# Rebalancing the last two quads' tail: carries, residuals, normalisation and stores across the SP, ACT, Vector and Pool queues

A Trainium2 kernel in raw Bass, reviewed for correctness before it was run.

## The reference

~~~python
import numpy as np
import jax
import jax.numpy as jnp
def _softmax(x, axis=-1):
    return jax.nn.softmax(x, axis=axis)
def _gelu(x):
    return jax.nn.gelu(x, approximate=True)
def _silu(x):
    return jax.nn.silu(x)
def _sigmoid(x):
    return jax.nn.sigmoid(x)
def _layernorm(x, axis=-1, eps=1e-5):
    m = jnp.mean(x, axis=axis, keepdims=True)
    v = jnp.var(x, axis=axis, keepdims=True)
    return (x - m) / jnp.sqrt(v + eps)
def _scatter_add(tgt, idx, src, axis=0):
    return tgt.at[idx].add(src)
def _segment_sum(src, seg, n):
    return jax.ops.segment_sum(src, seg, n)
kernel_name = 'mk_adj_resnorm_d2_adj_512_904aca'
def setup_inputs(seed: int = 0):
    np.random.seed(seed)
    _w = jnp.asarray
    def _rec_inputs():
        import jax
        import jax.numpy as jnp
        _gk = jax.random.key(seed)
        x = -0.0002928 + 1 * jax.random.normal(jax.random.fold_in(_gk, 1), (128, 128, 512), jnp.float32)
        _a = jax.random.bernoulli(jax.random.fold_in(_gk, 2), 0.0625, (128, 128))
        _a = jnp.logical_or(_a, jnp.swapaxes(_a, -1, -2))
        _a = jnp.logical_or(_a, jnp.eye(128, dtype=bool))
        _af = _a.astype(jnp.float32)
        adj = _af
        return x, adj
    x, adj = _rec_inputs()
    def _L0_gnn_setup():
        import jax, jax.numpy as jnp
        import numpy as np
        B, N, D, H = (4, 2048, 512, 8)
        HD = D // H
        key = jax.random.key(seed)
        ks = jax.random.split(key, 10)
        x = jax.random.normal(ks[0], (B, N, D), dtype=jnp.float32)
        adj = (jax.random.uniform(ks[1], (N, N)) < 0.1).astype(jnp.float32)
        s = 1.0 / np.sqrt(D)
        Wq = jax.random.normal(ks[2], (D, D), dtype=jnp.float32) * s
        Wk = jax.random.normal(ks[3], (D, D), dtype=jnp.float32) * s
        Wv = jax.random.normal(ks[4], (D, D), dtype=jnp.float32) * s
        Wo = jax.random.normal(ks[5], (D, D), dtype=jnp.float32) * s
        bq = jnp.zeros((D,), jnp.float32)
        bk = jnp.zeros((D,), jnp.float32)
        bv = jnp.zeros((D,), jnp.float32)
        bo = jnp.zeros((D,), jnp.float32)
        return {'x': x, 'adj': adj, 'Wq': Wq, 'bq': bq, 'Wk': Wk, 'bk': bk, 'Wv': Wv, 'bv': bv, 'Wo': Wo, 'bo': bo}
    _L0_gnn_all = _L0_gnn_setup()
    _L0_gnn_in = {k: v for k, v in _L0_gnn_all.items() if k in ('Wq', 'bq', 'Wk', 'bk', 'Wv', 'bv', 'Wo', 'bo', )}
    del _L0_gnn_all
    def _L1_gnn_setup():
        import jax, jax.numpy as jnp
        import numpy as np
        B, N, D = (4, 2048, 512)
        H, HD = (8, 64)
        key = jax.random.key(seed)
        ks = jax.random.split(key, 6)
        x = jax.random.normal(ks[0], (B, N, D), dtype=jnp.float32)
        adj = (jax.random.uniform(ks[1], (N, N)) < 0.1).astype(jnp.float32)
        adj = jnp.maximum(adj, jnp.eye(N, dtype=jnp.float32))
        s = 0.02
        Wq = jax.random.normal(ks[2], (D, H * HD), dtype=jnp.float32) * s
        Wk = jax.random.normal(ks[3], (D, H * HD), dtype=jnp.float32) * s
        Wv = jax.random.normal(ks[4], (D, H * HD), dtype=jnp.float32) * s
        bq = jnp.zeros((H * HD,), dtype=jnp.float32)
        bk = jnp.zeros((H * HD,), dtype=jnp.float32)
        bv = jnp.zeros((H * HD,), dtype=jnp.float32)
        return {'x': x, 'adj': adj, 'Wq': Wq, 'bq': bq, 'Wk': Wk, 'bk': bk, 'Wv': Wv, 'bv': bv}
    _L1_gnn_all = _L1_gnn_setup()
    _L1_gnn_in = {k: v for k, v in _L1_gnn_all.items() if k in ('Wq', 'bq', 'Wk', 'bk', 'Wv', 'bv', )}
    del _L1_gnn_all
    return {
        "x": x,
        "adj": adj,
        "L0_gnn_Wq": _L0_gnn_in["Wq"],
        "L0_gnn_bq": _L0_gnn_in["bq"],
        "L0_gnn_Wk": _L0_gnn_in["Wk"],
        "L0_gnn_bk": _L0_gnn_in["bk"],
        "L0_gnn_Wv": _L0_gnn_in["Wv"],
        "L0_gnn_bv": _L0_gnn_in["bv"],
        "L0_gnn_Wo": _L0_gnn_in["Wo"],
        "L0_gnn_bo": _L0_gnn_in["bo"],
        "L1_gnn_Wq": _L1_gnn_in["Wq"],
        "L1_gnn_bq": _L1_gnn_in["bq"],
        "L1_gnn_Wk": _L1_gnn_in["Wk"],
        "L1_gnn_bk": _L1_gnn_in["bk"],
        "L1_gnn_Wv": _L1_gnn_in["Wv"],
        "L1_gnn_bv": _L1_gnn_in["bv"],
    }
def reference(x, adj, L0_gnn_Wq, L0_gnn_bq, L0_gnn_Wk, L0_gnn_bk, L0_gnn_Wv, L0_gnn_bv, L0_gnn_Wo, L0_gnn_bo, L1_gnn_Wq, L1_gnn_bq, L1_gnn_Wk, L1_gnn_bk, L1_gnn_Wv, L1_gnn_bv):
    import jax
    import jax.numpy as jnp
    def _L0_gnn_ref(x, adj, Wq, bq, Wk, bk, Wv, bv, Wo, bo):
        import jax, jax.numpy as jnp
        import numpy as np
        B, N, D, H = (4, 2048, 512, 8)
        HD = D // H
        b, n, d = x.shape
        q = (x @ Wq + bq).reshape(b, n, H, HD)
        k = (x @ Wk + bk).reshape(b, n, H, HD)
        v = (x @ Wv + bv).reshape(b, n, H, HD)
        scores = jnp.einsum('bqhd,bkhd->bhqk', q, k) / jnp.sqrt(jnp.float32(HD))
        scores = scores + (1.0 - adj)[None, None, :, :] * -1000000000.0
        attn = jax.nn.softmax(scores, axis=-1)
        out = jnp.einsum('bhqk,bkhd->bqhd', attn, v).reshape(b, n, d)
        return out @ Wo + bo
    def _L1_gnn_ref(x, adj, Wq, bq, Wk, bk, Wv, bv):
        import jax, jax.numpy as jnp
        import numpy as np
        B, N, D = (4, 2048, 512)
        H, HD = (8, 64)
        b, n, _ = x.shape
        q = (x @ Wq + bq).reshape(b, n, H, HD)
        k = (x @ Wk + bk).reshape(b, n, H, HD)
        v = (x @ Wv + bv).reshape(b, n, H, HD)
        scores = jnp.einsum('bihd,bjhd->bhij', q, k) / jnp.sqrt(jnp.float32(HD))
        mask = jnp.where(adj == 0, jnp.float32(-1000000000.0), jnp.float32(0.0))
        scores = scores + mask[None, None, :, :]
        weights = jax.nn.softmax(scores, axis=-1)
        out = jnp.einsum('bhij,bjhd->bihd', weights, v)
        return out.reshape(b, n, H * HD)
    x = _layernorm(x + _L0_gnn_ref(x, adj, L0_gnn_Wq, L0_gnn_bq, L0_gnn_Wk, L0_gnn_bk, L0_gnn_Wv, L0_gnn_bv, L0_gnn_Wo, L0_gnn_bo), axis=-1)
    x = _layernorm(x + _L1_gnn_ref(x, adj, L1_gnn_Wq, L1_gnn_bq, L1_gnn_Wk, L1_gnn_bk, L1_gnn_Wv, L1_gnn_bv), axis=-1)
    return x
_drawn_inputs = setup_inputs
def setup_inputs(seed=0):
    import zlib
    import numpy as np
    out = dict(_drawn_inputs(seed))
    spreads = {'L0_gnn_bq': (0.0, 0.276),
     'L0_gnn_bk': (0.0, 0.8),
     'L0_gnn_bv': (0.0, 0.1),
     'L0_gnn_bo': (0.0, 0.1),
     'L1_gnn_bq': (0.0, 0.8),
     'L1_gnn_bk': (0.0, 0.8),
     'L1_gnn_bv': (0.0, 0.1)}
    factors = {}
    for name, (base, spread) in spreads.items():
        noise = np.random.default_rng([zlib.crc32(name.encode()), seed]).standard_normal(out[name].shape)
        drawn = base * np.exp(spread * noise) if base else spread * noise
        out[name] = jnp.asarray(drawn.astype(out[name].dtype))
    for name, factor in factors.items():
        out[name] = (out[name] * factor).astype(out[name].dtype)
    return out
~~~

## The kernel before

This version passed the check below.

Parts that the change does not touch are left out, as marked.

~~~python
from contextlib import ExitStack
import concourse.bass as bass
from concourse import mybir
F32 = mybir.dt.float32
F32R = mybir.dt.float32r
ALU = mybir.AluOpType
ACT = mybir.ActivationFunctionType
P = 128
NODES = 128
D = 512
H = 8
HD = D // H
NC = D // P
QB = 4
T = QB * NODES
SCALE = 1.0 / 8.0
EPS = 1e-5
SQ = 32
BLK = P // SQ
MASKED = -1000000000.0
BIG = 3.0e38
FIRST = ["k0", "q0", "v0", "o0"]
SECOND = ["k1", "q1", "v1"]
assert HD * 2 == P and NC * 2 == H and QB * NODES == 512
def adj_resnorm_kernel(nc, x_tok, x_feat, adj, wts, biases, out):
    G = x_feat.shape[0]
    with ExitStack() as ctx:
        def sb(name, shape, dt=F32):
            return ctx.enter_context(nc.sbuf_tensor(name, shape, dt))
        def sem(name):
            return ctx.enter_context(nc.semaphore(name))
        x1_tok = nc.dram_tensor("x1_tok", (G, QB, NODES, D), F32, kind="Internal").ap()
        x1_feat = nc.dram_tensor("x1_feat", (G, QB, P, BLK, NC * SQ), F32, kind="Internal").ap()
        w_next = {n: nc.dram_tensor(f"w_next_{n}", (D, D), F32, kind="Internal").ap() for n in SECOND}
# ... lines 35 to 63 left out
        stats = [norm[:, b, 0:6] for b in range(QB)]
        mean_var = [norm[:, b, 6:8] for b in range(QB)]
        var_eps = [norm[:, b, 8:9] for b in range(QB)]
        rstd = [norm[:, b, 9:10] for b in range(QB)]
        minus_half = sb("minus_half", [P, 1])
        first_raw = x_raw + x1_bias
        landing = [t[:].rearrange("p a b c -> p (a b c)") for t in prob] + \
                  [t[:].rearrange("p a b -> p (a b)") for t in prob_t]
        ring = [ctx.enter_context(nc.psum_tensor(f"ring{i}", [P, 512], F32)) for i in range(8)]
        K_BANK = [7, 4, 5, 6]
        V_BANK = [7, 4, 5, 6]
# ... lines 75 to 94 left out
        k_done = sem("k_done")
        q_done = sem("q_done")
        v_done = sem("v_done")
        k_set = sem("k_set")
        q_set = sem("q_set")
        v_set = sem("v_set")
        score_done = sem("score_done")
        masked_set = sem("masked_set")
        exp_set = sem("exp_set")
        inv_set = sem("inv_set")
        norm_set = sem("norm_set")
        turned_set = sem("turned_set")
        prob_t_in = [sem(f"prob_t_in{b}") for b in range(QB)]
        att_done = sem("att_done")
        at_hi_set = sem("at_hi_set")
        at_lo_set = sem("at_lo_set")
        wo_done = sem("wo_done")
        at1_blocks_set = sem("at1_blocks_set")
        at1_in = [sem(f"at1_in{b}") for b in range(QB)]
        sum_set = sem("sum_set")
        sum_pool = sem("sum_pool")
        stats_set = sem("stats_set")
        mean_set = sem("mean_set")
        eps_set = sem("eps_set")
        rstd_set = sem("rstd_set")
        ln_set = sem("ln_set")
        x1_turned_set = sem("x1_turned_set")
        x1_bias_set = sem("x1_bias_set")
        x1_feat_out = [sem(f"x1_feat_out{i}") for i in range(2)]
        x1_tok_out = [sem(f"x1_tok_out{i}") for i in range(2)]
        y_out = [sem(f"y_out{b}") for b in range(QB)]
        X_BEFORE = -2
        LAST = 2 * G - 1
        N0 = QB * G
        def need(eng, semaphore, value):
            if not isinstance(value, int) or value > 0:
                eng.wait_ge(semaphore, value)
        def half(t, h):
            return t[:, 2 * h:2 * h + 2, :].rearrange("p c n -> p (c n)")
        def columns(t, h):
            return t[:, :, 2 * P * h:2 * P * (h + 1)]
        def key_landing(h):
            return landing[h].rearrange("p (c n) -> p c n", c=NC)
        def features(t, b):
            return t[:, :, b * NODES:(b + 1) * NODES].rearrange("p c (r t) -> p r c t", r=BLK)
        def raw_view(t):
            return t[:].rearrange("p (r c t) -> p r c t", r=BLK, c=NC)
        def layer_of(quad):
            return quad // G if 0 <= quad < 2 * G else None
        def v_of(quad, b):
            return v_first[quad % 2] if b == 0 else v_other[b - 1]
        END_VALUES = {(LAST - 1, 1): 7, (LAST - 1, 2): 0, (LAST - 1, 3): 1,
                      (LAST, 0): 6, (LAST, 1): 7, (LAST, 2): 1, (LAST, 3): 6}
        END_ATTENTION = {(LAST - 1, 0): 2, (LAST - 1, 1): 3, (LAST - 1, 2): 4, (LAST - 1, 3): 5,
                         (LAST, 0): 0, (LAST, 1): 2, (LAST, 2): 3, (LAST, 3): 4}
        def key_bank(s, m):
            return 4 + m if s == LAST else K_BANK[m]
        def value_bank(s, b):
            return END_VALUES.get((s, b), V_BANK[b])
# ... lines 154 to 157 left out
        def by_head(t):
            return t.rearrange("p n (e c q) -> p e c n q", e=2, c=NC)
        def raw_of(quad, b):
            return x1[b - 2] if quad >= G + 3 and b >= 2 else x_raw[b % 2]
        def blocks1(a, b):
            return (x_raw + x1)[b] if a == LAST else (x1_bias + x1_turned)[b]
        def res_of(a, b):
            return k_all[:, b, :] if a == LAST else x_res[b][:]
        def turned_of(a, b):
            if a == LAST and b >= 2:
                return prob[b - 2][:].rearrange("p a c n -> p (a c n)").rearrange("p (n k) -> p n k", n=BLK)
            return turned[b % 2][:]
        def attention_turned(a, b):
            rows = q_all[:, b, :] if a == LAST else at_lo[b][:].rearrange("p c n -> p (c n)").bitcast(F32)
            return rows.rearrange("p (r c f) -> p r c f", r=BLK, c=NC)
        def carry_attention(eng, a, b):
            if a == LAST:
                eng.wait_ge(score_done, 2 * QB * (LAST + 1))
            else:
                eng.wait_ge(sum_set, QB * a + b - 3)
            eng.wait_ge(at1_blocks_set, QB * (a - G) + b + 1)
            for n in range(BLK):
                eng.dma_start(attention_turned(a, b)[:, n].rearrange("p c f -> p (c f)"),
                              blocks1(a, b)[n * SQ:(n + 1) * SQ].rearrange("p (n k) -> p n k", n=BLK)
                              ).then_inc(at1_in[b], 16)
        def store_y(eng, a, b):
            eng.wait_ge(ln_set, QB * a + b + 1)
            eng.dma_start(out[a - G, b], blocks1(a, b)[:]).then_inc(y_out[b], 16)
        block = ctx.enter_context(nc.Block())
        @block.sync
        def _(sp):
            def load_weight(n, h, to, landed):
                sp.dma_start(to.rearrange("p (c n) -> p c n", c=2),
                             wts[n].rearrange("(c p) n -> p c n", p=P)[:, 2 * h:2 * h + 2, :]).then_inc(landed, 16)
            def load_next(n, h):
                sp.dma_start(w_lo[n[0]][:, 2 * h:2 * h + 2, :].bitcast(F32),
                             w_next[n].rearrange("(c p) n -> p c n", p=P)[:, 2 * h:2 * h + 2, :]
                             ).then_inc(w_next_in[n][h], 16)
            def load_raw(s, b, layer):
                if layer == 0:
                    src = x_feat[s, b]
                else:
                    src = x1_feat[s - G, b].rearrange("p r k -> p (r k)")
                    sp.wait_ge(x1_feat_out[b % 2], 64 * (2 * (s - G) + b // 2 + 1))
                if s <= G + 2 or s == G + 3 and b < 2:
                    if s == 1 and b == 0:
                        sp.wait_ge(x_lo_set, 1)
                    elif s == 1 and b == 1:
                        sp.wait_ge(x_lo_first, 1)
                    else:
                        sp.wait_ge(x_lo_set, X_BEFORE + QB * s + b - 1)
                elif s == G + 3:
                    sp.wait_ge(x1_turned_set, N0)
                    sp.wait_ge(x1_bias_set, N0)
                else:
                    sp.wait_ge(x_lo_set, X_BEFORE + QB * s + b - 3)
                sp.dma_start(raw_of(s, b)[:], src).then_inc(raw_in[b], 16)
            def load_res(a, b):
                if a == LAST:
                    sp.wait_ge(score_done, 2 * QB * (LAST + 1))
                else:
                    need(sp, ln_set, QB * a + b - 3)
                if a < G:
                    src = x_tok[a, b]
                else:
                    src = x1_tok[a - G, b]
                    sp.wait_ge(x1_tok_out[b % 2], 16 * (2 * (a - G) + b // 2 + 1))
                sp.dma_start(res_of(a, b), src).then_inc(x_in[b], 16)
            def turn_probs(a, b):
                need(sp, att_done, QB * a + b - 3)
                sp.wait_ge(turned_set, 2 * (QB * a + b) + 2)
                for n in range(BLK):
# ... lines 230 to 239 left out
            def finished(f, b):
                if layer_of(f) == 0:
                    store_x1(f, b)
                else:
                    store_y(sp, f, b)
                if f + 1 < LAST:
                    load_res(f + 1, b)
            def step(s):
                a, f = s - 1, s - 2
                la, lf, nxt = layer_of(a), layer_of(f), layer_of(s + 1)
                early = 4 if s + 1 >= G + 3 else 2
                if nxt is not None:
                    for b in range(early):
# ... lines 253 to 256 left out
                    finished(f, 0)
                    finished(f, 1)
                if la is not None:
                    turn_probs(a, 3)
                if nxt is not None:
                    for b in range(early, QB):
                        load_raw(s + 1, b, nxt)
                if lf is not None:
                    finished(f, 2)
                    finished(f, 3)
                if s == G - 1:
                    sp.wait_ge(w_next_out, 16 * 3)
                    sp.wait_ge(k_done, NC * G)
                    for h in range(2):
                        load_next("k1", h)
                if s == G - 1:
                    sp.wait_ge(q_done, NC * G)
                    for h in range(2):
                        load_next("q1", h)
                if s == 0:
                    for n in SECOND:
                        sp.dma_start(w_next[n], wts[n]).then_inc(w_next_out, 16)
                if s == LAST:
                    for b in range(QB):
                        load_res(LAST, b)
                    turn_probs(LAST, 0)
                    carry_attention(sp, a, 0)
                    turn_probs(LAST, 1)
                    turn_probs(LAST, 2)
                    turn_probs(LAST, 3)
                    carry_attention(sp, LAST, 0)
                    carry_attention(sp, LAST, 1)
                    store_y(sp, a, 1)
                    carry_attention(sp, LAST, 3)
                    store_y(sp, a, 3)
                    store_y(sp, LAST, 0)
                    store_y(sp, LAST, 2)
                    return
                if la == 1:
                    carry_attention(sp, a, 0)
                    carry_attention(sp, a, 1)
                turn_probs(s, 0)
                if la == 1:
                    carry_attention(sp, a, 2)
                    carry_attention(sp, a, 3)
                turn_probs(s, 1)
                if s == G - 1:
                    sp.wait_ge(v_done, QB * G)
                    for h in range(2):
                        load_next("v1", h)
            def load_key_columns(h):
                sp.dma_start(key_landing(h), columns(wts["k0"].rearrange("(c p) n -> p c n", p=P), h)).then_inc(w_in[h], 16)
            sp.dma_start(first_raw[0][:], x_feat[0, 0]).then_inc(raw_in[0], 16)
            sp.dma_start(first_raw[1][:], x_feat[0, 1]).then_inc(raw_in[1], 16)
            load_key_columns(0)
            sp.dma_start(first_raw[2][:], x_feat[0, 2]).then_inc(raw_in[2], 16)
            sp.dma_start(first_raw[3][:], x_feat[0, 3]).then_inc(raw_in[3], 16)
            load_key_columns(1)
            for tile, n in ((bk_col[0], "bk0"), (bq_col[0], "bq0")):
                sp.dma_start(tile[:], biases[n + "_col"]).then_inc(cols_in, 16)
            load_weight("q0", 0, landing[2], w_in[2])
# ... lines 318 to 334 left out
        def _(pe):
            def feature_unit(bank, slot, par, m, done):
                cols = slice(m * P, m * P + P)
                for c in range(NC):
                    parts = [(w_hi[slot], xt_hi[par]), (w_hi[slot], xt_lo[par]), (w_lo[slot], xt_hi[par])]
                    for n, (wp, xp) in enumerate(parts):
                        last = pe.matmul(ring[bank][:], wp[:, c, cols], xp[:, c, :],
                                         start=(c == 0 and n == 0), stop=(c == NC - 1 and n == 2))
                last.then_inc(done, 1)
            def token_unit(bank, hi, lo, slot, done):
                for c in range(NC):
                    parts = [(hi(c), w_hi[slot]), (hi(c), w_lo[slot]), (lo(c), w_hi[slot])]
                    for n, (xp, wp) in enumerate(parts):
                        last = pe.matmul(ring[bank][:], xp, wp[:, c, :],
                                         start=(c == 0 and n == 0), stop=(c == NC - 1 and n == 2))
                last.then_inc(done, 1)
            def keys(s, m):
# ... lines 352 to 380 left out
            def step(s):
# ... lines 382 to 384 left out
                if lp is not None:
# ... lines 386 to 393 left out
                    for m in range(NC):
                        if m == 0:
                            need(pe, masked_set, 2 * QB * s)
                        else:
                            need(pe, v_set, QB * a + m + 1)
                        if first and m % 2 == 0:
                            pe.wait_ge(w_hi_set, m // 2 + 1)
                            pe.wait_ge(w_lo_set, m // 2 + 1)
                        keys(s, m)
                    if first or turn:
                        pe.wait_ge(w_hi_set, 4 if first else 12)
                        pe.wait_ge(w_lo_set, 4 if first else 12)
                    for m in range(NC):
                        if s == 1:
                            pe.wait_ge(bo_set, 1)
                        if layer_of(s - 2) == 0:
                            pe.wait_ge(sum_set, QB * (s - 2) + m + 1)
                        elif layer_of(s - 2) == 1:
                            pe.wait_ge(at1_blocks_set, QB * (s - 2 - G) + m + 1)
                        queries(s, m)
                    if first or turn:
                        pe.wait_ge(w_hi_set, 6 if first else 14)
                        pe.wait_ge(w_lo_set, 6 if first else 14)
                    pe.wait_ge(k_set, NC * s + NC)
                    values(s, 0)
# ... lines 419 to 487 left out
        def _(act):
# ... lines 489 to 501 left out
            def keys_out(s, m):
                act.wait_ge(k_done, NC * s + m + 1)
                need(act, score_done, 2 * QB * s)
                act.activation(k_all[:, m, :].rearrange("p (b j n) -> p b n j", b=QB, n=SQ),
                               ring[key_bank(s, m)][:].rearrange("p (b n j) -> p b n j", b=QB, j=BLK),
                               ACT.Identity, bias=bk_col[layer_of(s)][:, m:m + 1]).then_inc(k_set, 1)
            def queries_out(s, m):
                act.wait_ge(q_done, NC * s + m + 1)
                need(act, score_done, 2 * QB * s)
                act.activation(q_all[:, m, :], ring[m][:], ACT.Identity, bias=bq_col[layer_of(s)][:, m:m + 1]
                               ).then_inc(q_set, 1)
            def values_out(s, b):
                act.wait_ge(v_done, QB * s + b + 1)
                need(act, att_done, QB * (s - 1) + b + 1 if b > 0 else QB * (s - 2) + 1)
                act.activation(v_of(s, b)[:], ring[value_bank(s, b)][:], ACT.Copy).then_inc(v_set, 1)
            def exps(a, b):
# ... lines 518 to 524 left out
            def attention_high(a, b):
                act.wait_ge(att_done, QB * a + b + 1)
                need(act, wo_done, QB * a + b - 3)
                act.activation(at_hi[b][:].rearrange("p c n -> p (c n)"), ring[b][:], ACT.Copy
                               ).then_inc(at_hi_set, 1)
            def step(s):
                a = s - 1
                lp, la = layer_of(s), layer_of(a)
                if lp is not None:
                    for m in range(NC):
                        keys_out(s, m)
                        if s == 0 and m == 1:
                            first_high(4)
                            first_high(5)
                    for m in range(NC):
                        queries_out(s, m)
                        if s == 0 and m < 2:
                            first_high(6 + m)
                    if s == 0:
                        act.wait_ge(small_in, 16 * 5)
                    values_out(s, 0)
                    exps(s, 0)
                    exps(s, 1)
# ... lines 548 to 551 left out
                if s < LAST - 1:
                    values_out(s, 1)
                    values_out(s, 2)
                exps(s, 3)
                if s < LAST - 1:
                    values_out(s, 3)
                if s == G - 1:
                    for i in range(6):
                        second_high(i)
            first_x_high(1)
            key_high(0)
            first_x_high(3)
            key_high(1)
            first_high(2)
            first_high(3)
            act.wait_ge(cols_in, 16 * 2)
            def last_step():
                a = LAST - 1
                for m in range(NC):
                    keys_out(LAST, m)
                for m in range(NC):
                    queries_out(LAST, m)
                values_out(a, 1)
                exps(LAST, 0)
                exps(LAST, 1)
                values_out(a, 2)
                values_out(a, 3)
                exps(LAST, 2)
                exps(LAST, 3)
                values_out(LAST, 0)
                carry_attention(act, a, 1)
                values_out(LAST, 1)
                carry_attention(act, a, 2)
                values_out(LAST, 2)
                carry_attention(act, a, 3)
                values_out(LAST, 3)
                store_y(act, a, 0)
                carry_attention(act, LAST, 2)
                store_y(act, a, 2)
                store_y(act, LAST, 1)
                store_y(act, LAST, 3)
            for s in range(LAST):
                step(s)
            last_step()
        @block.vector
        def _(dve):
            def first_low(i):
                n = FIRST[i // 2][0]
                dve.wait_ge(w_hi_set, i + 1)
                dve.tensor_tensor(half(w_lo[n], i % 2), landing[i], half(w_hi[n], i % 2).bitcast(F32), ALU.subtract
                                  ).then_inc(w_lo_set, 1)
            def key_low(h):
                dve.wait_ge(w_hi_set, h + 1)
                dve.tensor_tensor(columns(w_lo["k"], h), key_landing(h), columns(w_hi["k"], h).bitcast(F32), ALU.subtract
                                  ).then_inc(w_lo_set, 1)
            def first_x_low(b):
                dve.wait_ge(x_hi_act, (b + 1) // 2)
                dve.tensor_tensor(features(xt_lo[0], b), raw_view(first_raw[b]), features(xt_hi[0], b).bitcast(F32),
                                  ALU.subtract).then_inc(x_lo_first, 1)
            def second_low(i):
                n = SECOND[i // 2][0]
                dve.wait_ge(w_hi_set, 9 + i)
                dve.tensor_tensor(half(w_lo[n], i % 2), half(w_lo[n], i % 2).bitcast(F32),
                                  half(w_hi[n], i % 2).bitcast(F32), ALU.subtract).then_inc(w_lo_set, 1)
            def x_high(s, b, raw):
                need(dve, v_done, QB * s - QB)
                dve.wait_ge(raw_in[b], 16 * (s + 1))
                dve.tensor_copy(features(xt_hi[s % 2], b), raw_view(raw)).then_inc(x_hi_set, 1)
            def constants():
                dve.wait_ge(small_in, 16 * 5)
                dve.tensor_scalar(mask[0][:], mask[0][:], -1.0, 1.0, ALU.mult, ALU.add).then_inc(mask_step, 1)
                dve.wait_ge(mask_step, 1)
                dve.tensor_scalar(mask[0][:], mask[0][:], MASKED / SCALE, None, ALU.mult).then_inc(mask_step, 1)
                dve.tensor_scalar(mask[1][:], mask[1][:], 0.0, MASKED / SCALE, ALU.is_equal, ALU.mult
                                  ).then_inc(mask_step, 1)
                dve.wait_ge(mask_step, 3)
                wide = bv0_col[:].unsqueeze(2).to_broadcast([P, NC, NODES])
                dve.tensor_copy(at_hi[0][:], wide).then_inc(bv_split, 1)
                dve.wait_ge(bv_split, 1)
                dve.tensor_tensor(at_lo[0][:], wide, at_hi[0][:].bitcast(F32), ALU.subtract).then_inc(bv_split, 1)
            def add_bias_product():
                dve.wait_ge(bv_wo_done, 1)
# ... lines 634 to 636 left out
            def mask_scores(s, b, layer):
                need(dve, turned_set, 2 * (QB * s + b) - 6)
                for i in range(2):
                    dve.wait_ge(score_done, 2 * (QB * s + b) + i + 1)
# ... lines 641 to 649 left out
            def turn_blocks(a, b):
                if a == LAST and b >= 2:
                    dve.wait_ge(turned_set, 2 * (QB * a + b) - 2)
                elif b >= 2:
                    dve.wait_ge(prob_t_in[b - 2], 64 * (a + 1))
                else:
                    need(dve, prob_t_in[b + 2], 64 * a)
                for i in range(2):
                    dve.wait_ge(norm_set, 2 * (QB * a + b) + i + 1)
                    dve.transpose(by_head(turned_of(a, b))[:, i],
                                  prob[b][:, i].rearrange("p h (n k) -> p h n k", k=SQ)).then_inc(turned_set, 1)
            def attention_low(a, b):
                dve.wait_ge(at_hi_set, QB * a + b + 1)
                dve.tensor_tensor(at_lo[b][:].rearrange("p c n -> p (c n)"), ring[b][:],
                                  at_hi[b][:].rearrange("p c n -> p (c n)").bitcast(F32), ALU.subtract
                                  ).then_inc(at_lo_set, 1)
            def residual0(a, b):
                dve.wait_ge(wo_done, QB * a + b + 1)
                dve.wait_ge(x_res_set, QB * a + b + 1)
                dve.tensor_tensor(x_res[b][:], ring[b][:], x_res[b][:], ALU.add).then_inc(sum_set, 1)
            def turn_attention(a, b):
                dve.wait_ge(att_done, QB * a + b + 1)
                if a == LAST:
# ... lines 673 to 675 left out
                elif b < 2:
                    dve.wait_ge(x1_tok_out[b], 16 * 2 * G)
                else:
                    dve.wait_ge(x1_feat_out[b - 2], 64 * 2 * G)
                dve.transpose(blocks1(a, b)[:].rearrange("p (n c f) -> p c n f", n=BLK, c=NC),
                              ring[att_bank(a, b)][:].rearrange("p (c q n) -> p c n q", c=NC, n=BLK)).then_inc(at1_blocks_set, 1)
            def residual1(a, b):
                dve.wait_ge(at1_in[b], 64 * (a - G + 1))
                dve.wait_ge(x_in[b], 16 * (a + 1))
                total = res_of(a, b).rearrange("p (c r f) -> p r c f", c=NC, r=BLK)
                dve.tensor_tensor(total, attention_turned(a, b), total, ALU.add).then_inc(sum_set, 1)
            def statistics(a, b, summed, value):
                done = QB * a + b + 1
                dve.wait_ge(summed, value)
                dve.bn_stats(stats[b], res_of(a, b)).then_inc(stats_set, 1)
                dve.wait_ge(stats_set, done)
                dve.bn_aggr(mean_var[b], stats[b]).then_inc(mean_set, 1)
                dve.wait_ge(mean_set, done)
                dve.tensor_scalar(var_eps[b], mean_var[b][:, 1:2], EPS, None, ALU.add).then_inc(eps_set, 1)
            def normalise(a, b):
                done = QB * a + b + 1
                dve.wait_ge(rstd_set, done)
                if a < G:
                    need(dve, x1_turned_set, done - 2)
                    need(dve, x1_bias_set, done - 2)
                    rows = x1[b % 2]
                else:
                    dve.wait_ge(at1_in[b], 64 * (a - G + 1))
                    rows = blocks1(a, b)
                dve.tensor_scalar(rows[:], res_of(a, b), mean_var[b][:, 0:1], rstd[b],
                                  ALU.subtract, ALU.mult).then_inc(ln_set, 1)
            def turn_x1(a, b):
                dve.wait_ge(ln_set, QB * a + b + 1)
                need(dve, x1_feat_out[b % 2], 64 * (2 * a + b // 2))
                dve.transpose(x1_turned[b % 2][:], x1[b % 2][:]).then_inc(x1_turned_set, 1)
            def finish_start(f, b):
                if layer_of(f) == 0:
                    residual0(f, b)
                else:
                    residual1(f, b)
                statistics(f, b, sum_set, QB * f + b + 1)
            def finish_end(f, b):
                normalise(f, b)
                if layer_of(f) == 0:
                    turn_x1(f, b)
            def end_of_program():
                a = LAST - 1
                for b in range(3):
                    mask_scores(LAST, b, 1)
                invert_sums(LAST, 0)
                mask_scores(LAST, 3, 1)
                invert_sums(LAST, 1)
                turn_blocks(LAST, 0)
                turn_attention(a, 0)
                turn_blocks(LAST, 1)
                turn_attention(a, 1)
                invert_sums(LAST, 2)
                turn_attention(a, 2)
                turn_attention(a, 3)
                turn_blocks(LAST, 2)
                invert_sums(LAST, 3)
                finish_start(a, 0)
                turn_blocks(LAST, 3)
                turn_attention(LAST, 0)
                finish_end(a, 0)
                statistics(a, 1, sum_pool, 1)
                turn_attention(LAST, 1)
                finish_end(a, 1)
                statistics(a, 2, sum_pool, 2)
                finish_end(a, 2)
                turn_attention(LAST, 2)
                turn_attention(LAST, 3)
                statistics(a, 3, sum_pool, 3)
                statistics(LAST, 0, sum_pool, 4)
                finish_end(a, 3)
                statistics(LAST, 1, sum_pool, 5)
                finish_end(LAST, 0)
                residual1(LAST, 2)
                statistics(LAST, 2, sum_set, QB * a + 2)
                finish_end(LAST, 1)
                residual1(LAST, 3)
                statistics(LAST, 3, sum_set, QB * a + 3)
                finish_end(LAST, 2)
                finish_end(LAST, 3)
            def step(s):
                a, f = s - 1, s - 2
                lp, la, lf = layer_of(s), layer_of(a), layer_of(f)
                if lf is not None:
                    finish_start(f, 0)
                    finish_start(f, 1)
                if la is not None:
                    invert_sums(a, 3)
                    turn_blocks(a, 2)
                if lf is not None:
                    finish_end(f, 0)
                    finish_end(f, 1)
                    finish_start(f, 2)
                    finish_start(f, 3)
                if la is not None:
                    turn_blocks(a, 3)
                if lf is not None:
                    finish_end(f, 2)
                    finish_end(f, 3)
                if s == 0:
                    first_low(6)
                    first_low(7)
                if s + 1 <= LAST:
                    for b in range(QB if s > 0 else 2):
                        x_high(s + 1, b, raw_of(s + 1, b))
                if s == LAST:
# ... lines 786 to 797 left out
                for b in range(QB):
                    if la == 0:
                        attention_low(a, b)
                    elif la == 1:
                        turn_attention(a, b)
                    if lp is not None and b == 1:
                        turn_blocks(s, 0)
                if lp is not None:
# ... lines 806 to 819 left out
            first_low(3)
            constants()
            first_low(4)
            first_low(5)
            for s in range(2 * G):
                step(s)
        @block.gpsimd
        def _(pool):
            def x_low(s, b, raw):
                pool.wait_ge(x_hi_set, X_BEFORE + QB * s + b + 1 if s > 0 else b // 2 + 1)
                pool.tensor_tensor(features(xt_lo[s % 2], b), raw_view(raw), features(xt_hi[s % 2], b).bitcast(F32),
                                   ALU.subtract).then_inc(x_lo_set, 1)
            def add_out_bias(a, b):
                pool.wait_ge(x_in[b], 16 * (a + 1))
                pool.tensor_tensor(x_res[b][:], x_res[b][:], bo_row[:], ALU.add).then_inc(x_res_set, 1)
            def normalise_probs(s, b):
                for i in range(2):
                    pool.wait_ge(inv_set, 2 * (QB * s + b) + i + 1)
                    pool.tensor_tensor(prob[b][:, i], prob[b][:, i],
                                       inv_sum[b][:, i, :].unsqueeze(2).to_broadcast([P, NC, NODES]), ALU.mult
                                       ).then_inc(norm_set, 1)
            def residual1(a, b):
                pool.wait_ge(at1_in[b], 64 * (a - G + 1))
                pool.wait_ge(x_in[b], 16 * (a + 1))
                total = res_of(a, b).rearrange("p (c r f) -> p r c f", c=NC, r=BLK)
                pool.tensor_tensor(total, attention_turned(a, b), total, ALU.add).then_inc(sum_pool, 1)
            def inverse_deviation(a, b):
                pool.wait_ge(eps_set, QB * a + b + 1)
                need(pool, ln_set, QB * a + b - 3)
                pool.tensor_tensor(rstd[b], var_eps[b], minus_half[:], ALU.pow).then_inc(rstd_set, 1)
            def add_value_bias(a, b):
                pool.wait_ge(ln_set, QB * a + b + 1)
                need(pool, x1_tok_out[b % 2], 16 * (2 * a + b // 2))
                pool.tensor_tensor(x1_bias[b % 2][:], x1[b % 2][:], bv1_row[:], ALU.add).then_inc(x1_bias_set, 1)
            def step(s):
                a, f = s - 1, s - 2
                lp, la, lf = layer_of(s), layer_of(a), layer_of(f)
                if lf is not None:
                    inverse_deviation(f, 0)
                    inverse_deviation(f, 1)
                if la is not None:
                    normalise_probs(a, 3)
                if lf == 0:
                    add_value_bias(f, 0)
                    add_value_bias(f, 1)
                if lf is not None:
                    inverse_deviation(f, 2)
                    inverse_deviation(f, 3)
                if lf == 0:
                    add_value_bias(f, 2)
                    add_value_bias(f, 3)
                if s + 1 <= LAST:
                    for b in range(QB):
                        x_low(s + 1, b, raw_of(s + 1, b))
                if s == 0:
                    pool.wait_ge(rows_in, 16 * 2)
                if s == 1:
                    pool.wait_ge(bo_set, 1)
                if la == 0:
                    for b in range(QB):
                        add_out_bias(a, b)
                if lp is not None:
                    normalise_probs(s, 0)
                    normalise_probs(s, 1)
                    normalise_probs(s, 2)
            pool.memset(minus_half[:], -0.5).then_inc(consts_set, 1)
            pool.wait_ge(consts_set, 1)
            x_low(0, 0, first_raw[0])
            x_low(0, 2, first_raw[2])
            for s in range(2 * G):
                step(s)
            a = LAST - 1
            normalise_probs(LAST, 3)
            inverse_deviation(a, 0)
            residual1(a, 1)
            residual1(a, 2)
            inverse_deviation(a, 1)
            residual1(a, 3)
            inverse_deviation(a, 2)
            residual1(LAST, 0)
            inverse_deviation(a, 3)
            residual1(LAST, 1)
            for b in range(QB):
                inverse_deviation(LAST, b)
def kernel(**inputs):
    import numpy as np
    import concourse.bacc as bacc
    from concourse.bass_utils import run_bass_kernel_spmd
    nc = bacc.Bacc("TRN2", target_bir_lowering=False, num_devices=1)
    x = np.asarray(inputs["x"])
    graphs = x.shape[0]
    quads = graphs // QB
    arrays = {
        "x_tok": np.ascontiguousarray(x.reshape(quads, QB, NODES, D)),
        "x_feat": np.ascontiguousarray(
            x.reshape(quads, QB, BLK, SQ, BLK, NC, SQ).transpose(0, 1, 6, 4, 2, 5, 3).reshape(quads, QB, P, D)),
        "adj": np.ascontiguousarray(
            np.asarray(inputs["adj"]).reshape(NODES, SQ, BLK).transpose(0, 2, 1).reshape(NODES, NODES)),
    }
    names = {"q0": "L0_gnn_Wq", "k0": "L0_gnn_Wk", "v0": "L0_gnn_Wv", "o0": "L0_gnn_Wo",
             "q1": "L1_gnn_Wq", "k1": "L1_gnn_Wk", "v1": "L1_gnn_Wv"}
    for short, name in names.items():
        w = np.asarray(inputs[name])
        if short != "o0":
            w = w.reshape(BLK, NC, SQ, D).transpose(1, 2, 0, 3).reshape(D, D)
        arrays[f"w_{short}"] = np.ascontiguousarray(w)
        bias = np.asarray(inputs[name.replace("_W", "_b")])
        arrays[f"b_{short}"] = np.ascontiguousarray(bias)
        arrays[f"b_{short}_col"] = np.ascontiguousarray(bias.reshape(NC, P).T)
    aps = {n: nc.dram_tensor(n, a.shape, mybir.dt.from_np(a.dtype), kind="ExternalInput").ap()
           for n, a in arrays.items()}
    out = nc.dram_tensor("out", (quads, QB, NODES, D), F32, kind="ExternalOutput").ap()
# ... lines 932 to 936 left out
~~~

## The change

The tail of the program is rescheduled so that the last two quads overlap better. The `turn_attention(LAST, b)` transposes move ahead of the finishing work of quad `LAST - 1`, and the carries and stores of that quad are dealt out differently between SP and ACT. Pool takes over the normalisation of graphs 2 and 3 of quad `LAST - 1`, counted on a new semaphore `ln_pool`, while Vector takes over the residual of graph 2. The counts on `ln_set`, `sum_set` and `sum_pool` are adjusted to the new split.

~~~diff
--- before.py
+++ after.py
@@ -117,8 +117,9 @@
         mean_set = sem("mean_set")
         eps_set = sem("eps_set")
         rstd_set = sem("rstd_set")
         ln_set = sem("ln_set")
+        ln_pool = sem("ln_pool")
         x1_turned_set = sem("x1_turned_set")
         x1_bias_set = sem("x1_bias_set")
         x1_feat_out = [sem(f"x1_feat_out{i}") for i in range(2)]
         x1_tok_out = [sem(f"x1_tok_out{i}") for i in range(2)]
@@ -180,9 +181,12 @@
                 eng.dma_start(attention_turned(a, b)[:, n].rearrange("p c f -> p (c f)"),
                               blocks1(a, b)[n * SQ:(n + 1) * SQ].rearrange("p (n k) -> p n k", n=BLK)
                               ).then_inc(at1_in[b], 16)
         def store_y(eng, a, b):
-            eng.wait_ge(ln_set, QB * a + b + 1)
+            if a == LAST - 1 and b >= 2:
+                eng.wait_ge(ln_pool, b - 1)
+            else:
+                eng.wait_ge(ln_set, QB * a + b + (1 if a < LAST else -1))
             eng.dma_start(out[a - G, b], blocks1(a, b)[:]).then_inc(y_out[b], 16)
         block = ctx.enter_context(nc.Block())
         @block.sync
         def _(sp):
@@ -279,17 +283,17 @@
                 if s == LAST:
                     for b in range(QB):
                         load_res(LAST, b)
                     turn_probs(LAST, 0)
-                    carry_attention(sp, a, 0)
                     turn_probs(LAST, 1)
                     turn_probs(LAST, 2)
                     turn_probs(LAST, 3)
+                    carry_attention(sp, a, 3)
                     carry_attention(sp, LAST, 0)
                     carry_attention(sp, LAST, 1)
                     store_y(sp, a, 1)
                     carry_attention(sp, LAST, 3)
-                    store_y(sp, a, 3)
+                    store_y(sp, a, 2)
                     store_y(sp, LAST, 0)
                     store_y(sp, LAST, 2)
                     return
                 if la == 1:
@@ -578,17 +582,17 @@
                 values_out(a, 3)
                 exps(LAST, 2)
                 exps(LAST, 3)
                 values_out(LAST, 0)
+                carry_attention(act, a, 0)
+                values_out(LAST, 1)
                 carry_attention(act, a, 1)
-                values_out(LAST, 1)
+                values_out(LAST, 2)
                 carry_attention(act, a, 2)
-                values_out(LAST, 2)
-                carry_attention(act, a, 3)
                 values_out(LAST, 3)
                 store_y(act, a, 0)
                 carry_attention(act, LAST, 2)
-                store_y(act, a, 2)
+                store_y(act, a, 3)
                 store_y(act, LAST, 1)
                 store_y(act, LAST, 3)
             for s in range(LAST):
                 step(s)
@@ -733,29 +737,28 @@
                 turn_attention(a, 2)
                 turn_attention(a, 3)
                 turn_blocks(LAST, 2)
                 invert_sums(LAST, 3)
-                finish_start(a, 0)
                 turn_blocks(LAST, 3)
                 turn_attention(LAST, 0)
+                finish_start(a, 0)
+                turn_attention(LAST, 1)
                 finish_end(a, 0)
                 statistics(a, 1, sum_pool, 1)
-                turn_attention(LAST, 1)
+                turn_attention(LAST, 2)
                 finish_end(a, 1)
-                statistics(a, 2, sum_pool, 2)
-                finish_end(a, 2)
-                turn_attention(LAST, 2)
+                residual1(a, 2)
                 turn_attention(LAST, 3)
-                statistics(a, 3, sum_pool, 3)
-                statistics(LAST, 0, sum_pool, 4)
-                finish_end(a, 3)
-                statistics(LAST, 1, sum_pool, 5)
+                statistics(a, 2, sum_set, QB * a + 2)
+                statistics(a, 3, sum_pool, 2)
+                statistics(LAST, 0, sum_pool, 3)
+                statistics(LAST, 1, sum_pool, 4)
                 finish_end(LAST, 0)
                 residual1(LAST, 2)
-                statistics(LAST, 2, sum_set, QB * a + 2)
+                statistics(LAST, 2, sum_set, QB * a + 3)
                 finish_end(LAST, 1)
                 residual1(LAST, 3)
-                statistics(LAST, 3, sum_set, QB * a + 3)
+                statistics(LAST, 3, sum_set, QB * a + 4)
                 finish_end(LAST, 2)
                 finish_end(LAST, 3)
             def step(s):
                 a, f = s - 1, s - 2
@@ -842,11 +845,19 @@
                 pool.wait_ge(at1_in[b], 64 * (a - G + 1))
                 pool.wait_ge(x_in[b], 16 * (a + 1))
                 total = res_of(a, b).rearrange("p (c r f) -> p r c f", c=NC, r=BLK)
                 pool.tensor_tensor(total, attention_turned(a, b), total, ALU.add).then_inc(sum_pool, 1)
+            def normalise(a, b):
+                pool.wait_ge(rstd_set, QB * a + b + 1)
+                pool.wait_ge(at1_in[b], 64 * (a - G + 1))
+                pool.tensor_scalar(blocks1(a, b)[:], res_of(a, b), mean_var[b][:, 0:1], rstd[b],
+                                   ALU.subtract, ALU.mult).then_inc(ln_pool, 1)
             def inverse_deviation(a, b):
                 pool.wait_ge(eps_set, QB * a + b + 1)
-                need(pool, ln_set, QB * a + b - 3)
+                if a == LAST and b >= 2:
+                    pool.wait_ge(ln_pool, b - 1)
+                else:
+                    need(pool, ln_set, QB * a + b - 3)
                 pool.tensor_tensor(rstd[b], var_eps[b], minus_half[:], ALU.pow).then_inc(rstd_set, 1)
             def add_value_bias(a, b):
                 pool.wait_ge(ln_set, QB * a + b + 1)
                 need(pool, x1_tok_out[b % 2], 16 * (2 * a + b // 2))
@@ -891,17 +902,20 @@
             a = LAST - 1
             normalise_probs(LAST, 3)
             inverse_deviation(a, 0)
             residual1(a, 1)
-            residual1(a, 2)
             inverse_deviation(a, 1)
             residual1(a, 3)
+            residual1(LAST, 0)
             inverse_deviation(a, 2)
-            residual1(LAST, 0)
+            residual1(LAST, 1)
             inverse_deviation(a, 3)
-            residual1(LAST, 1)
-            for b in range(QB):
-                inverse_deviation(LAST, b)
+            normalise(a, 2)
+            inverse_deviation(LAST, 0)
+            inverse_deviation(LAST, 1)
+            normalise(a, 3)
+            inverse_deviation(LAST, 2)
+            inverse_deviation(LAST, 3)
 def kernel(**inputs):
     import numpy as np
     import concourse.bacc as bacc
     from concourse.bass_utils import run_bass_kernel_spmd
~~~

## The check

The check is the build for the chip, then a run in the instruction-level simulator with its race detector on. The run must end, and the outputs must be finite and agree with the reference within bounds. The ways it can end:

A. it passes
B. a data race: two accesses to the same memory (SBUF, PSUM or DRAM) that nothing orders, a PSUM bank conflict among them
C. a semaphore race: a wait that different increments can meet, or an increment or clear that is not ordered with a wait and can change what the wait sees
D. deadlock or hang: instructions wait on each other for ever, whether the build finds the cycle, the simulator stops, or the run times out
E. NaN or inf turns up in an output or on the way
F. wrong values: finite, but they differ from the reference by more than the check allows
G. a read of memory that was never written or still holds another tile's data, or an access out of bounds
H. the build refuses the kernel: no space, an operand or instruction that the hardware rules do not allow, or a check of the builder such as low-precision accumulation
I. the chip stops the program with an error

## The review, before the run

Numbers used: G = 32, LAST = 63, a = 62, QB = 4.

**Counts, found safe.**
- `ln_set`: Vector now normalises only (62,0) and (62,1), so (63,b) brings it to 4·63+b-1. `store_y` waits for exactly that.
- `ln_pool`: it reaches 1 for (62,2) and 2 for (62,3), matching `b - 1`.
- `sum_set`: (62,0), (62,2), (63,2), (63,3) give QB·a+1 to QB·a+4, as waited.
- `sum_pool`: (62,1), (62,3), (63,0), (63,1) give 1 to 4, as waited.
- `eps_set` and `rstd_set` keep graph order on both engines.

**Deadlock.** ACT alternates `values_out(LAST, b+1)` with `carry_attention(act, a, b)`. Those carries need `turn_attention(a, b)` and, through `sum_set`, the previous quad's residual, both of which Vector runs earlier. Each Pool residual and `inverse_deviation` is fed by an earlier Vector step. No cycle was found in the visible code.

**Pool `normalise` inputs.** `rstd` is waited for directly. `mean_var` and `x_res` are covered by `eps_set` through `inverse_deviation`. `blocks1(a, b)` is free once `at1_in[b]` is complete. The operation and operands match the Vector form, so numerics should not move.

**`at1_in[b]`, the weakest place.** The carries of quads 62 and 63 share this semaphore, four DMAs of 16 each. In steady state `eng.wait_ge(sum_set, QB * a + b - 3)` keeps the next quad's carry behind the previous residual. For LAST that wait is replaced by `score_done`, so the order must come from `at1_blocks_set`, that is, from where Vector places `turn_attention(LAST, b)`.

Before the change, `finish_start(a, 0)` came before `turn_attention(LAST, 0)`. `statistics(a, 1, sum_pool, 1)` likewise came before `turn_attention(LAST, 1)`. Each old wait on `at1_in[b]` was therefore over before new increments could be issued.

Now `turn_attention(LAST, 0)` runs before `finish_start(a, 0)`. SP's `carry_attention(sp, LAST, 0)` may start as soon as `at1_blocks_set` reaches 4·31+1 = 125. ACT's `carry_attention(act, a, 0)` may still be in flight.

Nothing visible orders them. `att_done` for (63,0) needs `values_out(LAST, 0)`, which ACT executes before that carry. SP's preceding `carry_attention(sp, a, 3)` concerns another semaphore.

Vector's `residual1(a, 0)` waits for `at1_in[0]` ≥ 64·31 = 1984, starting from 1920. Increments from the ACT batch, the SP batch or a mixture can meet it. The Trainium skill's page "DMA: Bandwidth & Descriptors" describes this fault: two DMAs in flight on one semaphore can fill each other's count.

The same ordering is lost for the other graphs:
- b = 1: `turn_attention(LAST, 1)` precedes the `sum_pool` 1 wait.
- b = 2: `turn_attention(LAST, 2)` precedes Vector's `residual1(a, 2)`. Both carries are on ACT, but sharing a queue does not order completions.
- b = 3: SP's `carry_attention(sp, LAST, 3)` follows `store_y(sp, a, 1)`, but Pool's `residual1(a, 3)` comes after `inverse_deviation(a, 1)` and may still be waiting.

**`mean_var`, second suspicion.** This was private to Vector after `bn_aggr`; now Pool reads it too.
- b = 2 is closed: `finish_end(LAST, 0)` waits for `inverse_deviation(LAST, 0)`, which follows `normalise(a, 2)` on Pool.
- b = 3 is open: Pool runs `inverse_deviation(LAST, 1)`, then `normalise(a, 3)`. Vector passes `finish_end(LAST, 1)` on the former, then runs `residual1(LAST, 3)` and `bn_aggr(mean_var[3], …)`. No Vector wait covers `ln_pool` ≥ 2, so the overwrite is unordered with Pool's read of `mean_var[3]`. It comes later than the `at1_in[0]` fault.

**`rstd`, `var_eps`, `y_out`.** `rstd[2]` and `rstd[3]` are guarded by the `ln_pool` wait. `var_eps[3]` is last read by `inverse_deviation(a, 3)`, before `inverse_deviation(LAST, 0)`, so it is ordered. The stores remain one per graph and quad.

The least trust belongs to `at1_in[0]`, between `turn_attention(LAST, 0)` and `finish_start(a, 0)`.

Chances: A 9%, B 34%, C 50%, D 3%, E 0.5%, F 1.5%, G 0.5%, H 1%, I 0.5%.

Forecast: C

## The result

The version failed with a semaphore race.

~~~text
SemaphoreRace: SP (I-4752) increments semaphore 159:at1_in0 from 1984 to 2000 and is not ordered after DVE (I-37031)'s wait for it >= 1984, which can be met by Activation (I-26962) (incremented it to 1936), Activation (I-26963) (incremented it to 1952), Activation (I-26964) (incremented it to 1968), Activation (I-26965) (incremented it to 1984) and also by Activation (I-26963) (incremented it to 1952), Activation (I-26964) (incremented it to 1968), Activation (I-26965) (incremented it to 1984) and this update: on hardware the wait may pass after either.
~~~

## The repair

A later version passed the same check. Against the failing version:

~~~diff
--- before.py
+++ after.py
@@ -55,22 +55,19 @@
         bo_row = sb("bo_row", [P, D])
         bv1_row = sb("bv1_row", [P, D])
         bq_col = [sb(f"bq_col{l}", [P, NC]) for l in range(2)]
         bk_col = [sb(f"bk_col{l}", [P, NC]) for l in range(2)]
         bv0_col = sb("bv0_col", [P, NC])
         neg_max = [sb(f"neg_max{b}", [P, 2, NC]) for b in range(QB)]
         row_sum = [sb(f"row_sum{b}", [P, 2, NC]) for b in range(QB)]
         inv_sum = [sb(f"inv_sum{b}", [P, 2, NC]) for b in range(QB)]
         norm = sb("norm", [P, QB, 10])
-        stats = [norm[:, b, 0:6] for b in range(QB)]
-        mean_var = [norm[:, b, 6:8] for b in range(QB)]
-        var_eps = [norm[:, b, 8:9] for b in range(QB)]
-        rstd = [norm[:, b, 9:10] for b in range(QB)]
+        norm_last = mask[0][:, 0:QB * 10].rearrange("p (b n) -> p b n", b=QB)
         minus_half = sb("minus_half", [P, 1])
         first_raw = x_raw + x1_bias
         landing = [t[:].rearrange("p a b c -> p (a b c)") for t in prob] + \
                   [t[:].rearrange("p a b -> p (a b)") for t in prob_t]
         ring = [ctx.enter_context(nc.psum_tensor(f"ring{i}", [P, 512], F32)) for i in range(8)]
         K_BANK = [7, 4, 5, 6]
         V_BANK = [7, 4, 5, 6]
         w_in = [sem(f"w_in{i}") for i in range(8)]
         w_next_out = sem("w_next_out")
@@ -105,18 +102,19 @@
         norm_set = sem("norm_set")
         turned_set = sem("turned_set")
         prob_t_in = [sem(f"prob_t_in{b}") for b in range(QB)]
         att_done = sem("att_done")
         at_hi_set = sem("at_hi_set")
         at_lo_set = sem("at_lo_set")
         wo_done = sem("wo_done")
         at1_blocks_set = sem("at1_blocks_set")
         at1_in = [sem(f"at1_in{b}") for b in range(QB)]
+        at1_last_in = [sem(f"at1_last_in{b}") for b in range(QB)]
         sum_set = sem("sum_set")
         sum_pool = sem("sum_pool")
         stats_set = sem("stats_set")
         mean_set = sem("mean_set")
         eps_set = sem("eps_set")
         rstd_set = sem("rstd_set")
         ln_set = sem("ln_set")
         ln_pool = sem("ln_pool")
         x1_turned_set = sem("x1_turned_set")
@@ -124,18 +122,28 @@
         x1_feat_out = [sem(f"x1_feat_out{i}") for i in range(2)]
         x1_tok_out = [sem(f"x1_tok_out{i}") for i in range(2)]
         y_out = [sem(f"y_out{b}") for b in range(QB)]
         X_BEFORE = -2
         LAST = 2 * G - 1
         N0 = QB * G
         def need(eng, semaphore, value):
             if not isinstance(value, int) or value > 0:
                 eng.wait_ge(semaphore, value)
+        def norm_of(a, b):
+            return norm_last[:, b, :] if a == LAST else norm[:, b, :]
+        def stats(a, b):
+            return norm_of(a, b)[:, 0:6]
+        def mean_var(a, b):
+            return norm_of(a, b)[:, 6:8]
+        def var_eps(a, b):
+            return norm_of(a, b)[:, 8:9]
+        def rstd(a, b):
+            return norm_of(a, b)[:, 9:10]
         def half(t, h):
             return t[:, 2 * h:2 * h + 2, :].rearrange("p c n -> p (c n)")
         def columns(t, h):
             return t[:, :, 2 * P * h:2 * P * (h + 1)]
         def key_landing(h):
             return landing[h].rearrange("p (c n) -> p c n", c=NC)
         def features(t, b):
             return t[:, :, b * NODES:(b + 1) * NODES].rearrange("p c (r t) -> p r c t", r=BLK)
         def raw_view(t):
@@ -174,19 +182,24 @@
         def carry_attention(eng, a, b):
             if a == LAST:
                 eng.wait_ge(score_done, 2 * QB * (LAST + 1))
             else:
                 eng.wait_ge(sum_set, QB * a + b - 3)
             eng.wait_ge(at1_blocks_set, QB * (a - G) + b + 1)
             for n in range(BLK):
                 eng.dma_start(attention_turned(a, b)[:, n].rearrange("p c f -> p (c f)"),
                               blocks1(a, b)[n * SQ:(n + 1) * SQ].rearrange("p (n k) -> p n k", n=BLK)
-                              ).then_inc(at1_in[b], 16)
+                              ).then_inc(at1_last_in[b] if a == LAST else at1_in[b], 16)
+        def wait_carried(eng, a, b):
+            if a == LAST:
+                eng.wait_ge(at1_last_in[b], 64)
+            else:
+                eng.wait_ge(at1_in[b], 64 * (a - G + 1))
         def store_y(eng, a, b):
             if a == LAST - 1 and b >= 2:
                 eng.wait_ge(ln_pool, b - 1)
             else:
                 eng.wait_ge(ln_set, QB * a + b + (1 if a < LAST else -1))
             eng.dma_start(out[a - G, b], blocks1(a, b)[:]).then_inc(y_out[b], 16)
         block = ctx.enter_context(nc.Block())
         @block.sync
         def _(sp):
@@ -678,41 +691,41 @@
                 elif a > G:
                     dve.wait_ge(y_out[b], 16 * (a - G))
                 elif b < 2:
                     dve.wait_ge(x1_tok_out[b], 16 * 2 * G)
                 else:
                     dve.wait_ge(x1_feat_out[b - 2], 64 * 2 * G)
                 dve.transpose(blocks1(a, b)[:].rearrange("p (n c f) -> p c n f", n=BLK, c=NC),
                               ring[att_bank(a, b)][:].rearrange("p (c q n) -> p c n q", c=NC, n=BLK)).then_inc(at1_blocks_set, 1)
             def residual1(a, b):
-                dve.wait_ge(at1_in[b], 64 * (a - G + 1))
+                wait_carried(dve, a, b)
                 dve.wait_ge(x_in[b], 16 * (a + 1))
                 total = res_of(a, b).rearrange("p (c r f) -> p r c f", c=NC, r=BLK)
                 dve.tensor_tensor(total, attention_turned(a, b), total, ALU.add).then_inc(sum_set, 1)
             def statistics(a, b, summed, value):
                 done = QB * a + b + 1
                 dve.wait_ge(summed, value)
-                dve.bn_stats(stats[b], res_of(a, b)).then_inc(stats_set, 1)
+                dve.bn_stats(stats(a, b), res_of(a, b)).then_inc(stats_set, 1)
                 dve.wait_ge(stats_set, done)
-                dve.bn_aggr(mean_var[b], stats[b]).then_inc(mean_set, 1)
+                dve.bn_aggr(mean_var(a, b), stats(a, b)).then_inc(mean_set, 1)
                 dve.wait_ge(mean_set, done)
-                dve.tensor_scalar(var_eps[b], mean_var[b][:, 1:2], EPS, None, ALU.add).then_inc(eps_set, 1)
+                dve.tensor_scalar(var_eps(a, b), mean_var(a, b)[:, 1:2], EPS, None, ALU.add).then_inc(eps_set, 1)
             def normalise(a, b):
                 done = QB * a + b + 1
                 dve.wait_ge(rstd_set, done)
                 if a < G:
                     need(dve, x1_turned_set, done - 2)
                     need(dve, x1_bias_set, done - 2)
                     rows = x1[b % 2]
                 else:
-                    dve.wait_ge(at1_in[b], 64 * (a - G + 1))
+                    wait_carried(dve, a, b)
                     rows = blocks1(a, b)
-                dve.tensor_scalar(rows[:], res_of(a, b), mean_var[b][:, 0:1], rstd[b],
+                dve.tensor_scalar(rows[:], res_of(a, b), mean_var(a, b)[:, 0:1], rstd(a, b),
                                   ALU.subtract, ALU.mult).then_inc(ln_set, 1)
             def turn_x1(a, b):
                 dve.wait_ge(ln_set, QB * a + b + 1)
                 need(dve, x1_feat_out[b % 2], 64 * (2 * a + b // 2))
                 dve.transpose(x1_turned[b % 2][:], x1[b % 2][:]).then_inc(x1_turned_set, 1)
             def finish_start(f, b):
                 if layer_of(f) == 0:
                     residual0(f, b)
                 else:
@@ -836,34 +849,32 @@
                 pool.wait_ge(x_in[b], 16 * (a + 1))
                 pool.tensor_tensor(x_res[b][:], x_res[b][:], bo_row[:], ALU.add).then_inc(x_res_set, 1)
             def normalise_probs(s, b):
                 for i in range(2):
                     pool.wait_ge(inv_set, 2 * (QB * s + b) + i + 1)
                     pool.tensor_tensor(prob[b][:, i], prob[b][:, i],
                                        inv_sum[b][:, i, :].unsqueeze(2).to_broadcast([P, NC, NODES]), ALU.mult
                                        ).then_inc(norm_set, 1)
             def residual1(a, b):
-                pool.wait_ge(at1_in[b], 64 * (a - G + 1))
+                wait_carried(pool, a, b)
                 pool.wait_ge(x_in[b], 16 * (a + 1))
                 total = res_of(a, b).rearrange("p (c r f) -> p r c f", c=NC, r=BLK)
                 pool.tensor_tensor(total, attention_turned(a, b), total, ALU.add).then_inc(sum_pool, 1)
             def normalise(a, b):
                 pool.wait_ge(rstd_set, QB * a + b + 1)
-                pool.wait_ge(at1_in[b], 64 * (a - G + 1))
-                pool.tensor_scalar(blocks1(a, b)[:], res_of(a, b), mean_var[b][:, 0:1], rstd[b],
+                wait_carried(pool, a, b)
+                pool.tensor_scalar(blocks1(a, b)[:], res_of(a, b), mean_var(a, b)[:, 0:1], rstd(a, b),
                                    ALU.subtract, ALU.mult).then_inc(ln_pool, 1)
             def inverse_deviation(a, b):
                 pool.wait_ge(eps_set, QB * a + b + 1)
-                if a == LAST and b >= 2:
-                    pool.wait_ge(ln_pool, b - 1)
-                else:
+                if a < LAST:
                     need(pool, ln_set, QB * a + b - 3)
-                pool.tensor_tensor(rstd[b], var_eps[b], minus_half[:], ALU.pow).then_inc(rstd_set, 1)
+                pool.tensor_tensor(rstd(a, b), var_eps(a, b), minus_half[:], ALU.pow).then_inc(rstd_set, 1)
             def add_value_bias(a, b):
                 pool.wait_ge(ln_set, QB * a + b + 1)
                 need(pool, x1_tok_out[b % 2], 16 * (2 * a + b // 2))
                 pool.tensor_tensor(x1_bias[b % 2][:], x1[b % 2][:], bv1_row[:], ALU.add).then_inc(x1_bias_set, 1)
             def step(s):
                 a, f = s - 1, s - 2
                 lp, la, lf = layer_of(s), layer_of(a), layer_of(f)
                 if lf is not None:
                     inverse_deviation(f, 0)
~~~

## Why

The fault is that the carries of quads 62 and 63 into graph 0 count on the same semaphore, and the new schedule removed what kept them apart. The input has 128 graphs, so G = 32, LAST = 63 and a = 62.

`carry_attention` issues four DMAs per graph, each ending in `.then_inc(at1_in[b], 16)`. Before quad 62's carry, `at1_in[0]` stands at 64·30 = 1920. Quad 62's four DMAs, now issued by ACT through `carry_attention(act, a, 0)`, should raise it to 1984. Vector's `residual1(a, 0)` waits with `dve.wait_ge(at1_in[b], 64 * (a - G + 1))`, which is 64·31 = 1984.

Quad 63's carry, `carry_attention(sp, LAST, 0)`, adds its own 16s to the same semaphore. For LAST the guard on the previous residual is replaced by `score_done`, so the remaining order comes from `at1_blocks_set` ≥ 125, that is, from where Vector runs `turn_attention(LAST, 0)`.

Before the change, `finish_start(a, 0)` stood ahead of that call, so the 1984 had been reached before SP could start. Now `turn_attention(LAST, 0)` comes first. Vector raises `at1_blocks_set` to 125, SP may issue its DMAs, and Vector only then reaches the 1984 wait. ACT's four DMAs may still be in flight.

The message states this arithmetic. The wait can be met by ACT I-26962 to I-26965 (1936, 1952, 1968, 1984), or by I-26963 to I-26965 plus SP's I-4752. In the second case I-26962 is missing, yet 1920 + 4·16 is still 1984. The four consecutive numbers match the four trips of `for n in range(BLK)`, so I-26962 is the trip n = 0. Its columns of `attention_turned(a, 0)` need not have landed when the residual reads them.

The repair removes it with `at1_last_in` and `.then_inc(at1_last_in[b] if a == LAST else at1_in[b], 16)`. `wait_carried` sends every reader shown to the matching semaphore, with a wait for 64 on the LAST one. After that, 1984 on `at1_in[0]` needs all four ACT DMAs, because nothing else takes it past 1920, and 64 on `at1_last_in[0]` needs all four of SP's. This cures the fault: no early increment can stand in for a missing one. The same split covers graphs 1 to 3, which the message does not mention.

The rest of the repair concerns another matter. `norm_last`, `norm_of`, and the functions `stats`, `mean_var`, `var_eps` and `rstd` give LAST its own statistics, and so allow the `ln_pool` wait in `inverse_deviation` to go. That separates Pool's `normalise(a, 3)` from Vector's `bn_aggr` for (LAST, 3), which shared `mean_var[3]` with no visible wait between them.

The evidence does not settle several points. It does not show whether the `mean_var[3]` overlap or graphs 1 to 3 of `at1_in` would have been reported next, nor whether the semaphore split alone would pass (not run). I-37031 may be the wait in `residual1(a, 0)` or the equal one in Vector's `normalise(a, 0)`; the first comes earlier in code order and is the likelier.

## On a chip

Yes, it can do harm. The skill page "DMA: Bandwidth & Descriptors" says that two DMAs in flight on one semaphore can fill each other's count, and that stale data was observed on trn2; here `residual1(a, 0)` could add attention data that has not landed, giving wrong values with no error. No hardware run of this kernel is shown.

## The review in hindsight

The forecast was right, and so was the place. The deciding step was to see that for LAST the `sum_set` guard in `carry_attention` is replaced by `score_done`, then to compare the position of `turn_attention(LAST, 0)` with `finish_start(a, 0)` before and after the change. It named the wait value 1984, the start 1920 and the two batches that the tool later named.

One sentence was too strong: "Each old wait on `at1_in[b]` was therefore over before new increments could be issued." In the old order, Vector's `normalise(a, 0)`, reached from `finish_end(a, 0)`, came after `turn_attention(LAST, 0)` and waits for the same 1984. It was harmless there because the earlier wait in `residual1(a, 0)` had already required all four carries. The conclusion does not depend on the slip.

The second suspicion, the unordered reuse of `mean_var[3]`, would be a data race; the message does not confirm it. The repair does give LAST its own statistics, which agrees with it.

## What to carry to other kernels

When a schedule is reordered, list every semaphore that two successive batches of DMAs share, and find what keeps the second batch's increments from standing in for the first's, such as a line that makes the first batch's waiter pass before the second batch can start. If that line was only the program order of a third engine, moving one instruction can remove it. Where the last trip swaps a steady-state guard for another wait, check its ordering separately. Giving the overlapping batch its own semaphore removes the ambiguity of the count, as the repair did here; whether the two batches share memory is a separate check.
